# A change to a kernel

A Trainium2 kernel in raw Bass. Each change is traced through the code before it is run; then its result is given, and at the end why.

## The inputs

The reference program's inputs, by name, type and shape:

~~~text
L0_attn_x: float32 [8, 256, 128]
L0_attn_Wq: float32 [128, 128]
L0_attn_bq: float32 [128]
L0_attn_Wk: float32 [128, 128]
L0_attn_bk: float32 [128]
L0_attn_Wv: float32 [128, 128]
L0_attn_bv: float32 [128]
L0_attn_Wo: float32 [128, 128]
L0_attn_bo: float32 [128]
L0_ffn_wg: float32 [64, 128]
L0_ffn_shared_w1: float32 [768, 128]
L0_ffn_shared_w2: float32 [128, 384]
L0_ffn_expert_w1: float32 [64, 768, 128]
L0_ffn_expert_w2: float32 [64, 128, 384]
L1_attn_Wq: float32 [4, 128, 128]
L1_attn_bq: float32 [4, 128]
L1_attn_Wk: float32 [4, 128, 128]
L1_attn_bk: float32 [4, 128]
L1_attn_Wv: float32 [4, 128, 128]
L1_attn_bv: float32 [4, 128]
L1_attn_Wo: float32 [4, 128, 128]
L1_attn_bo: float32 [4, 128]
L1_attn_W1: float32 [4, 128, 512]
L1_attn_b1: float32 [4, 512]
L1_attn_W2: float32 [4, 512, 128]
L1_attn_b2: float32 [4, 128]
L1_attn_ln1_s: float32 [4, 128]
L1_attn_ln1_b: float32 [4, 128]
L1_attn_ln2_s: float32 [4, 128]
L1_attn_ln2_b: float32 [4, 128]
L1_attn_lnf_s: float32 [128]
L1_attn_lnf_b: float32 [128]
L1_ffn_w_router: float32 [128]
L1_ffn_w_block: float32 [128, 128]
~~~

## The kernel

This version passes the check below. Parts that the changes do not touch are left out, as marked.

~~~python
from contextlib import ExitStack
import numpy as np
import concourse.bass as bass
from concourse import mybir
ALU = mybir.AluOpType
ACT = mybir.ActivationFunctionType
AX = mybir.AxisListType
F32 = mybir.dt.float32
F16 = mybir.dt.float16
I32 = mybir.dt.int32
U32 = mybir.dt.uint32
P = 128
D = 128
# ... lines 14 to 16 left out
GT = 4
GROUP = GT * P
GROUPS = TOK // GROUP
HEADS, DH = 16, 8
NE, TOPK, CAP, FFN = 64, 8, 160, 384
FB = FFN // P
# ... lines 23 to 35 left out
C_ID = C_SEL + 32 * DH
# ... lines 37 to 73 left out
        self.eng, self.sem, self.n, self.off = eng, sem, 0, 0
# ... lines 75 to 87 left out
def program(nc, cst, xt0, xr0, l0w, l0p, l0r, bo0, l0s, ew, l1w, l1p, l1r, fin_r, mod_w, out):
    with ExitStack() as ctx:
# ... lines 90 to 92 left out
        def sem(name):
            if name not in sems:
                sems[name] = ctx.enter_context(nc.semaphore(name))
            return sems[name]
        bank = [ctx.enter_context(nc.psum_tensor(f"bank{i}", [P, 512], F32)) for i in range(8)]
        dispatch_dram = nc.dram_tensor("dispatch_rows", [TOK, ROUTED], F32).ap()
        returned_dram = nc.dram_tensor("returned_rows", [TOK * TOPK, D], F32).ap()
        C = sb("consts", [C_ALL])
        ident = C[:, C_ID:C_ID + P]
# ... lines 102 to 109 left out
        def carve(parts, at=0):
            made = {}
            for name, shape, dt in parts:
# ... lines 113 to 119 left out
                elif len(shape) == 3:
# ... lines 121 to 139 left out
        NORMS = {"first": (0, 0), "combine": (0, GROUPS), "final": (0, 2 * GROUPS),
# ... lines 141 to 152 left out
        hidden = sb("hidden", [3 * FB, GROUP])
# ... lines 154 to 156 left out
        token16 = hidden[:, 3 * FB - 1].bitcast(F16)
# ... lines 158 to 173 left out
        B = carve([("h", (GROUPS, GT, D), F32), ("ht", (GROUPS, GROUP), F32), ("q", (GROUPS, GROUP), F32),
# ... lines 175 to 185 left out
                  gates[:].rearrange("p i e -> p (i e)")[:, 0:RB * ROUTED], small[:, 0:RB * ROUTED]]
        got_at += [arena[:, TILES * RA * EG // 2 * q:TILES * RA * EG // 2 * q + RB * ROUTED] for q in range(GOT - 4)]
        got = [a.rearrange("p (b c) -> p b c", c=ROUTED) for a in got_at]
        E = {"back": x1t[:, 0:BACK * RB * D].rearrange("p (u b c) -> p u b c", u=BACK, b=RB)}
        flat_hidden = hidden[:].rearrange("p a n -> p (a n)")
        at = 0
        for name, shape in (("xt", (2, EG, RB * RA)), ("yt", (2, RB, P)), ("silu", (2, FB * CAP)), ("prod", (2, FB * CAP))):
            n = int(np.prod(shape))
            E[name] = flat_hidden[:, at:at + n].rearrange("p (u n) -> p u n", u=2)
            if len(shape) == 3:
# ... lines 196 to 201 stand in the diff
        def cols(buf, g):
            return buf[:, bass.ds(g * GROUP, GROUP)]
        def bank3(b, n=P):
            return bank[b][:, 0:GT * n].rearrange("p (i n) -> p i n", n=n)
        def norm_stats(v, ch, kind, n, g, src, shifted=False):
            s = 2 * NORMS[kind][0] + g % 2
            for i in range(GT):
                k = ch.did(v.bn_stats(stats[:, s, i, :], src[:, i, :]))
            ch.after(k)
            v.sem_inc(sem("steps"))
# ... lines 212 to 216 left out
            v.tensor_scalar(veps[:, s, :], mv[:, s, :, 1], EPS_LN, None, ALU.add).then_inc(
                sem(f"var{NORMS[kind][0]}_ready"), 1)
        def norm_rstd(pool, kind, n, g):
            which, before = NORMS[kind]
            s = 2 * which + g % 2
            pool.wait_ge(sem(f"var{which}_ready"), before + n + 1)
            pool.tensor_tensor(rstd[:, s, :], veps[:, s, :], minus_half[:], ALU.pow).then_inc(
                sem(f"rstd{which}_ready"), 1)
        def norm_shift(pool, kind, n, g):
            which, before = NORMS[kind]
            s = 2 * which + g % 2
            pool.wait_ge(sem(f"rstd{which}_ready"), before + n + 1)
            pool.tensor_tensor(shift[:, s, :], neg_mean[:, s, :], rstd[:, s, :], ALU.mult).then_inc(
                sem(SHIFTS[kind][0]), 1)
        def norm_apply_scalar(act, kind, n, g, src, dst, done):
            s = 2 * NORMS[kind][0] + g % 2
# ... lines 233 to 236 left out
            ins.then_inc(sem(done), 1)
        def norm_apply(v, kind, n, g, src, dst, done):
            which, before = NORMS[kind]
            s = 2 * which + g % 2
            v.wait_ge(sem(f"rstd{which}_ready"), before + n + 1)
# ... lines 242 to 244 left out
            ins.then_inc(sem(done), 1)
        LAG = 2
# ... lines 247 to 257 left out
        scores = flat_ring[:, at:at + 2 * GROUP].rearrange("p (s n) -> p s n", s=2)
# ... lines 259 to 278 left out
        own_s, place_s, chosen_m = (small[:, 800 + 16 * k:816 + 16 * k] for k in range(3))
        x2, state, plus = x1, shared, x1t[:].rearrange("p (i d) -> p i d", d=D)
# ... lines 281 to 334 left out
        def _(sp):
# ... lines 336 to 353 left out
            for g in range(GROUPS):
                sp.wait_ge(sem("x1_ready"), g + 1)
                sp.dma_start(rows[:, GT * g:GT * g + GT, 0:D], tiles(x1, g)).then_inc(sem("rows_out"), 16)
                if g:
                    sp.wait_ge(sem("gates_ready"), g)
                    sp.dma_start(rows[:, GT * (g - 1):GT * g, D:ROUTED], tiles(gates, g - 1)).then_inc(sem("rows_out"), 16)
            sp.wait_ge(sem("gates_ready"), GROUPS)
            sp.dma_start(rows[:, GT * (GROUPS - 1):, D:ROUTED], tiles(gates, GROUPS - 1)).then_inc(sem("rows_out"), 16)
# ... lines 362 to 388 left out
            for g in range(GROUPS):
                sp.wait_ge(sem("out_ready"), g + 1)
                sp.dma_start(tiles(out, g), B["h"][:, g]).then_inc(sem("out_done"), 16)
            sp.wait_ge(sem("out_done"), 16 * GROUPS)
        @block.tensor
        def _(pe):
            cum, ones = C[:, C_CUM:C_CUM + P], C[:, C_ONES:C_ONES + P]
            tile_of = lambda t: slice(P * t, P * t + P)
# ... lines 397 to 420 left out
            def sum_keys(g):
# ... lines 422 to 425 left out
                for t in range(GT):
                    if t % 2:
                        pe.matmul(to[:, tile_of(t)], A["kp"][:, g % 2, t - 1, :], ones, start=True, stop=False)
                    mm = pe.matmul(to[:, tile_of(t)], A["kp"][:, g % 2, t, :], cum, start=(t % 2 == 0), stop=True)
                mm.then_inc(sem("cum_mm"), 1)
            def sum_products(g, k):
# ... lines 432 to 438 left out
                for t in range(GT):
                    mm = pe.matmul(bank[3 + c % 3][:, tile_of(t)], A["kvp"][:, g % 2, t, P * e:P * e + P], cum,
# ... lines 441 to 451 left out
            def denominators(g):
# ... lines 453 to 457 left out
                for t in range(GT):
                    mm = pe.matmul(bank[0][:, HEADS * t:HEADS * t + HEADS],
                                   A["prod"][:, CUMS * g % 4, tile_of(t)], head, start=True, stop=True)
# ... lines 461 to 471 left out
            def add_state(g):
                pe.wait_ge(sem("kvm0_ready"), g + 1)
                for b in range(2):
                    pe.matmul(bank[6][:, tile_of(2 * b + 1)], A["kvm"][:, b, :], A["q"][:, g % 2, tile_of(2 * b + 1)],
                              start=False, stop=False)
            def turn_denominators(g):
                pe.wait_ge(sem("wide_ready"), g + 1)
                pe.wait_ge(sem("kvm0_ready"), g + 1)
                for t in range(GT):
                    mm = pe.transpose(bank[1][:, tile_of(t)], A["wide"][:, t, :], ident)
                mm.then_inc(sem("turned_den"), 1)
            def attention_out(g, to):
# ... lines 484 to 490 left out
                for t in range(GT):
                    mm = pe.matmul(bank[to][:, tile_of(t)], A["ant"][:, tile_of(t)], w0[:, W_O:W_O + P],
                                   start=True, stop=True)
                mm.then_inc(sem("wo_mm"), 1)
            def turn_x1(g):
# ... lines 496 to 498 left out
                elif g + 1 < GROUPS:
# ... lines 500 to 502 left out
                for t in range(GT):
                    mm = pe.transpose(bank[2][:, tile_of(t)], x1[:, GT * g + t, :], ident)
# ... lines 505 to 517 left out
            def ranks(g):
                if g == 0:
                    pe.wait_ge(sem("codes_ready"), 1)
                pe.wait_ge(sem("masks_ready"), g + 1)
                if g < GROUPS - 1:
                    pe.wait_ge(sem("xs_ready"), g + 2 if g < GROUPS - 2 else GROUPS - 1)
                else:
                    pe.wait_ge(sem("rank_read"), g)
                mask = R["mask"][:, GT * NE * g:GT * NE * g + GT * NE]
                wide = lambda row, n: row.unsqueeze(1).to_broadcast([P, n, NE])
                pe.matmul(bank[7][:, 0:GT * NE], tri16[:], mask, start=True, stop=False)
                if g:
                    pe.wait_ge(sem("carry_ready"), g)
                    pe.matmul(bank[7][:, 0:GT * NE], ones16[:], wide(carry[:, g % 2, :], GT), start=False, stop=False)
                for t in range(GT - 1):
                    mm = pe.matmul(bank[7][:, NE * (t + 1):NE * GT], ones16[:], wide(mask[:, NE * t:NE * t + NE], GT - 1 - t),
                                   start=False, stop=(t == GT - 2))
                mm.then_inc(sem("rank_mm"), 1)
            sw1, sw2 = sw[:, NE:NE + 2 * FFN], sw[:, NE + 2 * FFN:].rearrange("p (f d) -> p f d", d=D)
            def shared_hidden(g, f):
                m = FB * g + f
                if m == 0:
                    pe.wait_ge(sem("logits_ready"), GROUPS - 1)
                    pe.wait_ge(sem("x1t_ready"), GROUPS - 1)
                elif m < 3:
                    pe.wait_ge(sem("cum_read"), CUMS * GROUPS)
                    pe.wait_ge(sem("an_ready"), GROUPS)
                elif m == 4:
                    pe.wait_ge(sem("logits_ready"), GROUPS)
                    pe.wait_ge(sem("x1t_ready"), GROUPS)
                else:
                    pe.wait_ge(sem("hidden_ready"), m - 1 if m == 3 else m - 2)
                up, plain = hidden_banks(m)
                pe.matmul(bank[up][:], sw1[:, P * (FB + f):P * (FB + f) + P], cols(x1t, g), start=True, stop=True)
                pe.matmul(bank[plain][:], sw1[:, P * f:P * f + P], cols(x1t, g), start=True, stop=True).then_inc(
                    sem("hidden_mm"), 1)
            def shared_rows(g):
                pe.wait_ge(sem("hidden_ready"), (g + 1) * FB)
# ... lines 556 to 559 left out
                for t in range(GT):
                    for f in range(FB):
                        mm = pe.matmul(bank[7][:, P * t:P * t + P], hidden[:, FB * g + f, P * t:P * t + P],
                                       sw2[:, f, :], start=(f == 0), stop=(f == FB - 1))
# ... lines 564 to 567 left out
            for g in range(GROUPS):
# ... lines 569 to 576 left out
                if g >= 2:
                    ranks(g - 2)
# ... lines 579 to 583 left out
                    turn_x1(g - 1)
                sum_heads(g, 1)
                if g:
                    route_logits(g - 1)
                sum_products(g, 5)
                add_state(g)
                turn_denominators(g)
                sum_products(g, 6)
                sum_heads(g, 2)
                sum_products(g, 7)
# ... lines 594 to 605 stand in the diff
            def find_slots(call):
                if call >= 2:
                    pe.wait_ge(sem("slots_read"), call - 1)
                if call == 1:
                    pe.wait_ge(sem("hidden_ready"), 4)
                for k, q in enumerate(FOUND[call]):
                    pe.wait_ge(sem("one_hots_ready"), 2 * q + 2)
                    for u in range(2):
                        at = 2 * RB * EG * (2 * k + u)
                        lo = EG * (2 * q + u)
# ... lines 616 to 621 left out
            shared_hidden(1, 2)
# ... lines 623 to 626 left out
            def turn_inputs(Q, c):
# ... lines 628 to 631 left out
                else:
                    if Q >= 3:
                        pe.wait_ge(sem("back_read"), 2 * (Q - 3) + 2)
                    elif Q == 0:
                        pe.wait_ge(sem("slots_read"), len(FOUND) - 1)
                for k, b in enumerate(REST if c else FIRST):
                    mm = pe.transpose(bank[6 if c else 7][:, P * k:P * k + P], got[Q % GOT][:, b, 0:D], ident)
                return mm
            def turn_results(Q, c):
# ... lines 641 to 649 left out
                for k, b in enumerate(REST if c else FIRST):
                    mm = pe.transpose(bank[6 if c else 7][:, P * k:P * k + P], E["yt"][:, Q % 2, b, :], ident)
                return mm
            def expert_hidden(n):
                for part in (1, 0):
                    for f in range(FB):
                        mm = pe.matmul(bank[2 * (n % 2) + part][:, CAP * f:CAP * f + CAP],
                                       ring[:, n % RING, P * (FB * part + f):P * (FB * part + f) + P],
                                       E["xt"][:, n // EG % 2, n % EG, :], start=True, stop=True)
                return mm
            def expert_result(n):
# ... lines 661 to 663 left out
                for f in range(FB):
                    mm = pe.matmul(bank[4 + n % 2][:, 0:CAP], ring[:, n % RING, P * (2 * FB + f):P * (2 * FB + f) + P],
                                   E["prod"][:, n % 2, CAP * f:CAP * f + CAP], start=(f == 0), stop=(f == FB - 1))
# ... lines 667 to 670 left out
            for n in range(NE):
                Q, j = n // EG, n % EG
                if n >= LAG:
                    done = expert_result(n - LAG)
                if j == 0 and Q >= 2:
                    done = turn_results(Q - 2, 1)
                elif Q == NEG - 1 and j >= 2:
                    done = turn_results(Q - 1, j - 2)
                elif j in (1, 2) and Q < NEG - 1:
                    done = turn_inputs(Q + 1, j - 1)
                elif j == 3 and Q >= 1:
                    done = turn_results(Q - 1, 0)
                if n:
                    done.then_inc(sem("rows_mm"), 1)
# ... lines 685 to 692 left out
            def turn_late(g):
                for t in range(GT):
                    mm = pe.transpose(bank[4 + g % 2][:, tile_of(t)], x1[:, GT * g + t, :], ident)
                mm.then_inc(sem("turned_x1"), 1)
            def late_hidden(g, f):
                m = FB * g + f
                pe.wait_ge(sem("x1t_ready"), GROUPS + g - SOON + 1)
                if m < FB * SOON + 2:
# ... lines 701 to 703 left out
                pe.matmul(bank[2 * (m % 2) + 1][:], sw1[:, P * (FB + f):P * (FB + f) + P], B["ht"][:, g], start=True, stop=True)
                pe.matmul(bank[2 * (m % 2)][:], sw1[:, P * f:P * f + P], B["ht"][:, g], start=True, stop=True).then_inc(
                    sem("hidden_mm"), 1)
            def late_rows(g):
                pe.wait_ge(sem("hidden_ready"), (g + 1) * FB)
                for t in range(GT):
                    for f in range(FB):
                        mm = pe.matmul(bank[4 + g % 2][:, tile_of(t)], late[FB * (g - SOON) + f][:, tile_of(t)],
                                       sw2[:, f, :], start=(f == 0), stop=(f == FB - 1))
# ... lines 713 to 715 left out
            for f in range(FB):
                late_hidden(SOON, f)
            for f in range(FB):
# ... lines 719 to 721 left out
            def turn(src, b, done):
                for t in range(GT):
                    mm = pe.transpose(bank[b][:, P * t:P * t + P], src[:, t, :], ident)
                mm.then_inc(sem(done), 1)
            def turn_norm1(n, k, g):
# ... lines 727 to 729 left out
                turn(B["h"][:, g], 0, "turned1")
            def project(n, k, g, l):
# ... lines 732 to 735 left out
                elif k:
                    pe.wait_ge(sem("mid_ready"), n)
                pe.matmul(bank[2][:], w_qkv[:, 0:P], B["ht"][:, g], start=True, stop=True).then_inc(sem("q1_mm"), 1)
                if k >= GROUPS - 1:
                    pe.wait_ge(sem("relu_ready"), FFB * (n - 2))
                elif k == 2:
                    pe.wait_ge(sem("relu_ready"), 2)
                elif k == 0:
                    pe.wait_ge(sem("base_ready"), SOON + 1)
                for h in range(2):
                    for t in range(2):
                        mm = pe.matmul(bank[3 + h][:, 2 * D * t:2 * D * t + 2 * D],
                                       B["ht"][:, g, P * (2 * h + t):P * (2 * h + t) + P], w_qkv[:, P:3 * P],
                                       start=True, stop=True)
                    mm.then_inc(sem("kv1_mm"), 1)
            def sum_kv(n, k, g):
# ... lines 752 to 754 left out
                elif k >= 2:
# ... lines 756 to 768 left out
            def turn_attention(n, k, g):
# ... lines 770 to 772 left out
                turn(B["h"][:, g], 1, "turned2")
            def output(n, k, g, l):
# ... lines 775 to 778 left out
                elif k < ITEMS - 1:
# ... lines 780 to 782 left out
                for t in range(GT):
                    mm = pe.matmul(bank[2][:, P * t:P * t + P], B["ht"][:, g, P * t:P * t + P], w_o,
                                   start=True, stop=True)
                mm.then_inc(sem("out1_mm"), 1)
            def turn_norm2(n, k, g):
# ... lines 788 to 790 left out
                elif k < ITEMS - 2:
# ... lines 792 to 794 left out
                turn(B["h"][:, g], 0, "turned3")
            def up(n, k, g, l):
                pe.wait_ge(sem("xt_then_up_in"), 16 * (l + 2))
                pe.wait_ge(sem("h2t_ready"), n + 1)
                for f in range(FFB):
                    if k >= ITEMS - 2 and (f < 2 or k == ITEMS - 1):
                        pe.wait_ge(sem("relu_ready"), FFB * (n - 1) + f + 1)
                    elif f == 0:
                        pe.wait_ge(sem("z_ready"), 2 * (n + (3 if k else 2)))
                    elif f == 2:
                        pe.wait_ge(sem("an1_ready"), n + 2)
                    pe.matmul(bank[(3, 4, 6, 7)[f]][:], w_up[:, P * f:P * f + P], B["ht"][:, g], start=True,
                              stop=True).then_inc(sem("up_mm"), 1)
            def down(n, k, g, l):
                pe.wait_ge(sem("sw_then_down_in"), 16 * (l + 2))
                pe.wait_ge(sem("relu_ready"), FFB * (n + 1))
                if k < ITEMS - 2:
                    pe.wait_ge(sem("kvm_ready"), n + 3)
                else:
                    pe.wait_ge(sem("x_ready"), GROUPS + n)
                for t in range(GT):
                    for f in range(FFB):
                        mm = pe.matmul(bank[5][:, P * t:P * t + P],
                                       B["relu"][:, g % 2, f, P * t:P * t + P], w_down[:, P * f:P * f + P],
                                       start=(f == 0), stop=(f == FFB - 1))
# ... lines 820 to 830 stand in the diff
                    pe.wait_ge(sem("mid_ready"), ITEMS)
                else:
                    pe.wait_ge(sem("scores_ready"), g)
                pe.wait_ge(sem("x3t_ready"), g + 1)
                pe.matmul(bank[2][:], mod_sb[:, 0:P], B["ht"][:, g], start=True, stop=True).then_inc(
# ... lines 836 to 844 stand in the diff
                else:
                    pe.wait_ge(sem("h2t_ready"), ITEMS)
                for t in range(GT):
                    mm = pe.matmul(bank[0][:, P * t:P * t + P], B["ht"][:, g, P * t:P * t + P], mod_sb[:, P:2 * P],
                                   start=True, stop=True)
                mm.then_inc(sem("block_mm"), 1)
            def slot(t, k, l):
                g = k % GROUPS
                sum_kv(t - 1, k - 1, (g - 1) % GROUPS)
                turn_norm1(t, k, g)
# ... lines 855 to 861 left out
            def tail():
# ... lines 863 to 868 left out
                output(last, last, g, LAYERS - 1)
                up(last - 1, last - 1, g - 1, LAYERS - 1)
                down(last - 1, last - 1, g - 1, LAYERS - 1)
                turn_x3(0)
                turn_norm2(last, last, g)
                score(0)
                up(last, last, g, LAYERS - 1)
                own_scores(0)
                down(last, last, g, LAYERS - 1)
                transform(0)
# ... lines 879 to 890 stand in the diff
                for k in range(TOPK):
                    mm = pe.matmul(bank[b][:, tile_of(t)], ident, spare[i][:, D * k:D * k + D], start=(k == 0),
                                   stop=(k == TOPK - 1))
                mm.then_inc(sem("rows_summed"), 1)
            def fill():
                sum_rows(3, 0, 3)
                sum_rows(GT + 2, 6, 2)
                sum_rows(GT + 3, 6, 3)
                sum_rows(2 * GT, 1, 0)
                sum_rows(2 * GT + 1, 1, 1)
# ... lines 901 to 924 left out
        def _(act):
# ... lines 926 to 936 left out
            def widen_denominators(g):
# ... lines 938 to 940 left out
                act.activation(A["wide"].rearrange("p i (e h) -> p i e h", h=HEADS),
                               rden[:, g % 2].rearrange("p (i h) -> p i h", h=HEADS).unsqueeze(2).to_broadcast(
                                   [P, GT, DH, HEADS]), ACT.Copy).then_inc(sem("wide_ready"), 1)
            def keep_denominators(g):
# ... lines 945 to 947 left out
                act.activation(A["inv"], bank[1][:], ACT.Copy).then_inc(sem("inv_den_ready"), 1)
            def keep_x1t(g):
                act.wait_ge(sem("turned_x1"), g + 1)
                act.activation(cols(x1t, g), bank[2][:], ACT.Copy).then_inc(sem("x1t_ready"), 1)
            def keep_logits(g):
                act.wait_ge(sem("logits_mm"), g + 1)
                act.activation(tiles(logits, g), bank3(0, NE), ACT.Copy).then_inc(sem("logits_ready"), 1)
            def exp_gates(g):
# ... lines 956 to 960 left out
                act.activation(tiles(best_exp, g), tiles(best_exp, g), ACT.Exp).then_inc(sem("best_exp_ready"), 1)
            def scale_gates(g):
                act.wait_ge(sem("inv_sum_ready"), g + 1)
                act.wait_ge(sem("gates_exp"), g + 1)
                for i in range(GT * g, GT * g + GT):
                    ins = act.activation(gates[:, i, :], gates[:, i, :], ACT.Copy, scale=inv_sum[:, i:i + 1])
                ins.then_inc(sem("gates_ready"), 1)
            def keep_high_bits(g):
                act.wait_ge(sem("b_index"), g + 1)
                act.activation(group_of(bi16, g), group_of(logits_i, g), ACT.Copy).then_inc(sem("bi_ready"), 1)
# ... lines 971 to 973 left out
            def keep_shared(g):
                act.wait_ge(sem("shared_mm"), g + 1)
                act.activation(tiles_at(shared, g), bank3(7), ACT.Copy).then_inc(sem("shared_ready"), 1)
            act.wait_ge(sem("l0p_then_mod_in"), 32)
            parts_of_q(0)
            act.wait_ge(sem("minus_one_ready"), 1)
            exp_of_k(0)
            act.wait_ge(sem("first_consts_in"), 16)
            for made, at, n in ((tri16, C_TRI, P), (ones16, C_ONES, P), (a_code, C_A, RA * EG)):
                ins = act.activation(made[:], C[:, at:at + n], ACT.Copy)
            ins.then_inc(sem("codes_ready"), 1)
            for g in range(GROUPS):
                if g + 1 < GROUPS:
                    parts_of_q(g + 1)
# ... lines 988 to 1001 stand in the diff
                    act.activation(b_code[:].rearrange("p (b q e) -> p b q e", b=RB, e=EG),
                                   C[:, C_B:C_B + RB * EG].rearrange("p (b e) -> p b e", e=EG).unsqueeze(2).to_broadcast(
                                       [P, RB, NEG, EG]), ACT.Copy)
                    act.activation(token16.rearrange("p (i e) -> p i e", e=NE),
                                   C[:, C_TOK:C_TOK + TILES].unsqueeze(2).to_broadcast([P, TILES, NE]),
                                   ACT.Copy).then_inc(sem("codes_ready"), 1)
            shared_silu(0)
# ... lines 1009 to 1016 stand in the diff
            shared_silu(2)
            shared_silu(3)
            shared_silu(4)
            keep_shared(0)
            shared_silu(5)
            keep_shared(1)
            def silu_of(n):
                if n >= 2:
                    act.wait_ge(sem("prod_g_ready"), n - 1)
                act.activation(E["silu"][:, n % 2, :], bank[2 * (n % 2) + 1][:, 0:FB * CAP], ACT.Silu).then_inc(
                    sem("silu_ready"), 1)
            def keep_result(n):
                act.activation(E["yt"][:, n // EG % 2].rearrange("p b (a e) -> p b a e", e=EG)[:, :, :, n % EG],
                               bank[4 + n % 2][:, 0:CAP].rearrange("p (b a) -> p b a", a=RA), ACT.Copy).then_inc(
# ... lines 1031 to 1038 left out
            for g in range(SOON, GROUPS):
                act.wait_ge(sem("turned_x1"), GROUPS + g - SOON + 1)
                act.activation(B["ht"][:, g], bank[4 + g % 2][:], ACT.Copy).then_inc(sem("x1t_ready"), 1)
            for m in range(FB * SOON, FB * GROUPS):
                act.wait_ge(sem("hidden_mm"), m + 1)
                act.activation(late[m - FB * SOON], bank[2 * (m % 2) + 1][:], ACT.Silu).then_inc(sem("hidden_read"), 1)
            def norm1_columns(n, g, l):
                act.wait_ge(sem("turned1"), n + 1)
                act.sem_inc(sem("steps"))
                act.activation(B["ht"][:, g], bank[0][:], ACT.Identity, bias=layer_col(l, 2),
                               scale=layer_col(l, 1)).then_inc(sem("ht_ready"), 1)
            def exp_q(n, k, g, l):
# ... lines 1051 to 1053 left out
                act.sem_inc(sem("steps"))
# ... lines 1055 to 1062 left out
            def attention_columns(n, g):
                act.wait_ge(sem("turned2"), n + 1)
                act.activation(B["ht"][:, g], bank[1][:], ACT.Copy).then_inc(sem("at_ready"), 1)
            def norm2_columns(n, g, l):
                act.wait_ge(sem("turned3"), n + 1)
                act.sem_inc(sem("steps"))
                act.activation(B["ht"][:, g], bank[0][:], ACT.Identity, bias=layer_col(l, 4),
                               scale=layer_col(l, 3)).then_inc(sem("h2t_ready"), 1)
            def relus(n, g, l, which=range(FFB)):
                for f in which:
                    act.wait_ge(sem("up_mm"), FFB * n + f + 1)
                    act.sem_inc(sem("steps"))
                    act.activation(B["relu"][:, g % 2, f], bank[(3, 4, 6, 7)[f]][:], ACT.Relu,
                                   bias=layer_col(l, 5 + f)).then_inc(sem("relu_ready"), 1)
            def apply_second(g):
# ... lines 1078 to 1084 stand in the diff
                act.wait_ge(sem("q_mm_then_score_mm"), GROUPS + g + 1)
# ... lines 1086 to 1092 stand in the diff
                               ACT.Gelu_apprx_tanh).then_inc(sem("gelu_ready"), 1)
            def twice(g):
                act.activation(B["kp"][:, g], tiles(state, g), ACT.Copy, scale=2.0).then_inc(sem("twice_ready"), 1)
            def slot(t, k, l):
                g = k % GROUPS
                if item(k, 0):
                    norm1_columns(t, g, layer_of(l, k, 0))
                    exp_q(t, k, g, layer_of(l, k, 0))
                if item(k, 1):
                    attention_columns(t - 1, (g - 1) % GROUPS)
# ... lines 1103 to 1141 left out
            def begin_x(g):
                norm_apply_scalar(act, "combine", g, g, B["h"][:, g], tiles(x2, g), "x2_ready")
            def apply_norm1(g):
                norm_apply_scalar(act, "norm1", g, g, tiles(state, g), B["h"][:, g], "h1_ready")
# ... lines 1146 to 1170 left out
        def _(pool):
# ... lines 1172 to 1185 left out
            def add_bias(g):
# ... lines 1187 to 1189 left out
                pool.tensor_tensor(tiles(xr, g), tiles(xr, g), bo_bc[:].unsqueeze(1).to_broadcast([P, GT, D]),
                                   ALU.add).then_inc(sem("xr_ready"), 1)
# ... lines 1192 to 1246 left out
            def add_bo(n, g, l):
                pool.wait_ge(sem("h1_ready"), n + 1)
                pool.sem_inc(sem("steps"))
                pool.tensor_tensor(tiles(plus, g), tiles(state, g), row_of(l, 2), ALU.add).then_inc(sem("plus_bo"), 1)
            def add_b2(n, g, l):
                pool.wait_ge(sem("mid_ready"), n + 1)
                pool.sem_inc(sem("steps"))
                pool.tensor_tensor(tiles(plus, g), tiles(state, g), row_of(l, 3), ALU.add).then_inc(sem("plus_b2"), 1)
# ... lines 1255 to 1281 left out
                if k == ITEMS - 1:
                    norm_rstd(pool, "final", 0, 0)
                    add_last_bias(3)
            def add_last_bias(g):
                pool.wait_ge(sem("xr_then_fin_in"), 32)
                pool.wait_ge(sem("x_ready"), g + 1)
                pool.tensor_tensor(tiles(x2, g), tiles(x2, g), fin_rows[:, D:2 * D].unsqueeze(1).to_broadcast([P, GT, D]),
                                   ALU.add).then_inc(sem("plus_lnf"), 1)
            def scale_shift(kind, done, f):
                if f >= 2:
# ... lines 1292 to 1301 stand in the diff
                add_b2(last - 1, g - 1, LAYERS - 1)
                scale_shift("second", "x3_ready", 0)
                norm_rstd(pool, "norm2", last, g)
                add_b2(last, g, LAYERS - 1)
                norm_rstd(pool, "final", 1, 1)
# ... lines 1307 to 1320 stand in the diff
            pipeline(pool, fill, slot, tail)
        @block.vector
        def _(v):
            ch = Chain(v, sem("vector_step"))
            v.wait_ge(sem("l0p_then_mod_in"), 32)
            ch.after(ch.did(v.tensor_scalar(kv_bias[:, 0:D], kv_bias[:, 0:D], 1.0, None, ALU.add)))
            def add_kv_bias(g):
                if g >= 2:
                    v.wait_ge(sem("kvp_ready"), products_done(g - 2, 1))
                    v.wait_ge(sem("state0_mm"), g - 1)
                for h in range(2):
                    v.wait_ge(sem("kv_mm"), 2 * g + h + 1)
                    v.tensor_tensor(A["z"][:, g % 2, 2 * h:2 * h + 2, :],
                                    bank[1 + h][:].rearrange("p (i n) -> p i n", i=2),
                                    kv_bias[:].unsqueeze(1).to_broadcast([P, 2, 2 * D]), ALU.add).then_inc(
                        sem("z0_ready"), 1)
            def query(g):
# ... lines 1338 to 1340 left out
                v.scalar_tensor_tensor(A["q"][:, g % 2], A["eq"], 1.0, A["rq"], ALU.min, ALU.add).then_inc(
# ... lines 1342 to 1375 left out
            def first_residual(g):
# ... lines 1377 to 1380 left out
                v.tensor_tensor(A["xs"], bank3(7 if g < GROUPS - 1 else 1), tiles(xr, g), ALU.add).then_inc(sem("xs_ready"), 1)
                v.wait_ge(sem("xs_ready"), g + 1)
                norm_stats(v, ch, "first", g, g, A["xs"])
            def best_of(g):
# ... lines 1385 to 1388 left out
                v.tensor_scalar(minus_top[:, GT * g:GT * g + GT], tiles(best8, g)[:, :, 0], -1.0, None, ALU.mult)
                v.tensor_tensor(tiles(best_exp, g), tiles(best8, g), tiles(best8, g)[:, :, 0:1].to_broadcast([P, GT, TOPK]),
# ... lines 1391 to 1397 left out
            def places_of(g):
# ... lines 1399 to 1402 left out
                v.tensor_tensor_scan(group_of(place16, g), new_token[:], mask, 0.0, ALU.mult, ALU.add)
                if g < GROUPS - 1:
                    if g >= 2:
                        v.wait_ge(sem("rank_mm"), g)
                    ch.after(ch.did(v.tensor_reduce(taken, mask.rearrange("p (i e) -> p e i", i=GT), AX.X, ALU.add)))
                    if g:
                        ins = v.tensor_tensor(carry[:, (g + 1) % 2, :], taken, carry[:, g % 2, :], ALU.add)
# ... lines 1410 to 1412 left out
            def invert_sums(g):
                v.wait_ge(sem("best_exp_ready"), g + 1)
                ch.after(ch.did(v.tensor_reduce(top_sum[:, GT * g:GT * g + GT], tiles(best_exp, g), AX.X, ALU.add)))
# ... lines 1416 to 1419 left out
            def split_ranks(g):
# ... lines 1421 to 1424 left out
                v.scalar_tensor_tensor(group_of(logits_i, g), bank[7][:, 0:GT * NE], -float(BIAS), group_of(R["mask"], g),
                                       ALU.add, ALU.mult).then_inc(sem("rank_read"), 1)
# ... lines 1427 to 1502 left out
            def indices(call):
# ... lines 1504 to 1510 left out
                ch.after(ch.did(v.tensor_reduce(slots[:, qs].rearrange("p g t b -> p g (t b)"), picked[:, 0:n], AX.X,
                                                ALU.add)))
                tok1, place1 = slots[:, qs, 0, :], slots[:, qs, 1, :]
                t8, pad = (index_parts[:, h, 0:n] for h in range(2))
                v.tensor_scalar(gather_all[:, qs], tok1, -1.0, 0.0, ALU.add, ALU.max)
                v.scalar_tensor_tensor(t8, tok1, float(TOPK), place1, ALU.mult, ALU.add)
                ch.after(ch.did(v.tensor_scalar(pad, tok1, 0.0, float(SKIP + TOPK + 1), ALU.is_equal, ALU.mult)))
                v.scalar_tensor_tensor(scatter_all[:, qs], t8, -float(TOPK + 1), pad, ALU.add, ALU.add).then_inc(
# ... lines 1519 to 1558 left out
            def gates_of(Q):
# ... lines 1560 to 1562 left out
                v.tensor_reduce(slot_gate[:, Q, :], picked_gate[:], AX.X, ALU.add).then_inc(sem("slot_gate_ready"), 1)
            def product(n):
                v.wait_ge(sem("silu_ready"), n + 1)
                v.tensor_tensor(E["prod"][:, n % 2, :], bank[2 * (n % 2)][:, 0:FB * CAP], E["silu"][:, n % 2, :],
# ... lines 1567 to 1582 left out
            for n in range(NE):
# ... lines 1584 to 1588 left out
                elif Q == NEG - 1 and j >= 2:
                    rows_back(Q - 1, j - 2)
                elif j in (1, 2) and Q < NEG - 1:
                    columns_of(Q + 1, j - 1)
                elif j == 3 and Q >= 1:
# ... lines 1594 to 1600 left out
            def add_base(g):
                if g < SOON:
                    v.wait_ge(sem("shared_ready"), g + 1)
                    rows = tiles(shared, g)
                else:
                    v.wait_ge(sem("shared_mm"), g + 1)
                    rows = bank3(4 + g % 2)
                v.tensor_tensor(tiles(shared, g), rows, tiles(x1, g), ALU.add).then_inc(sem("base_ready"), 1)
            def late_product(m):
                v.wait_ge(sem("hidden_read"), m + 1)
                v.tensor_tensor(late[m - FB * SOON], bank[2 * (m % 2)][:], late[m - FB * SOON], ALU.mult).then_inc(
# ... lines 1612 to 1614 left out
            for m in range(FB * SOON, FB * GROUPS):
# ... lines 1616 to 1621 left out
            def add_rows(g, first, count):
                rows = spare_rows(g, first, count)
                for width in (4 * D, 2 * D):
                    ch.after(ch.did(v.tensor_tensor(rows[:, :, 0:width], rows[:, :, 0:width],
                                                    rows[:, :, width:2 * width], ALU.add)))
                return ch.did(v.tensor_tensor(H[:, g, first:first + count, :], rows[:, :, 0:D], rows[:, :, D:2 * D], ALU.add))
# ... lines 1628 to 1631 left out
            def add_to_base(g, first, count, rows):
                return ch.did(v.tensor_tensor(H[:, g, first:first + count], rows,
                                              tiles(shared, g)[:, first:first + count], ALU.add))
            def collect_first(k):
# ... lines 1636 to 1639 left out
                ch.after(add_to_base(0, 3, 1, bank3(0)[:, 3:4]))
                norm_stats(v, ch, "combine", 0, 0, H[:, 0])
            def collect_second(k):
# ... lines 1643 to 1646 left out
                ch.after(add_to_base(1, 2, 2, bank3(6)[:, 2:4]))
                norm_stats(v, ch, "combine", 1, 1, H[:, 1], shifted=True)
            def collect_third():
                v.wait_ge(sem("base_ready"), 3)
                v.wait_ge(sem("rows_summed"), 7)
                return add_to_base(2, 0, GT, bank3(1))
            def collect_fourth():
                v.wait_ge(sem("base_ready"), 4)
                v.wait_ge(sem("rows_summed"), 11)
                return add_to_base(3, 0, GT, bank3(1))
# ... lines 1657 to 1659 left out
            def begin_state(g):
                if g == 0:
                    norm_apply(v, "combine", g, g, H[:, g], tiles(x2, g), "x2_ready")
                v.wait_ge(sem("x2_ready"), g + 1)
                for h in range(2):
                    ins = v.scalar_tensor_tensor(state[:, GT * g + 2 * h:GT * g + 2 * h + 2, :],
                                                 x2[:, GT * g + 2 * h:GT * g + 2 * h + 2, :], root_d, pe_rows,
                                                 ALU.mult, ALU.add)
                ins.then_inc(sem("x_ready"), 1)
            def features(n, g, l):
                for h in range(2):
                    v.wait_ge(sem("kv1_mm"), 2 * n + h + 1)
                    v.tensor_tensor(zrow(g)[:, 2 * h:2 * h + 2, 0:2 * D],
                                    bank[3 + h][:].rearrange("p (i n) -> p i n", i=2),
                                    lrows[:, bass.ds(l, 1), 0:2 * D].to_broadcast([P, 2, 2 * D]), ALU.add).then_inc(
# ... lines 1675 to 1677 left out
                v.scalar_tensor_tensor(B["q"][:, g], bank[2][:], bq_up[:, bass.ds(l, 1)], B["eq"][:, g % 2], ALU.add,
# ... lines 1679 to 1690 left out
            def divide(n, g):
# ... lines 1692 to 1694 left out
                for h in range(2):
                    k = ch.did(v.tensor_scalar(den1[:, s, 2 * h:2 * h + 2, :], parts[h][:, :, D:D + HEADS],
                                               EPS_ATTN, None, ALU.add))
# ... lines 1698 to 1705 left out
            def residual1(n, g):
                v.wait_ge(sem("out1_mm"), n + 1)
                v.wait_ge(sem("plus_bo"), n + 1)
                v.tensor_tensor(tiles(state, g), bank3(2), tiles(plus, g), ALU.add).then_inc(sem("mid_ready"), 1)
            def residual2(n, g):
                v.wait_ge(sem("down_mm"), n + 1)
                v.wait_ge(sem("plus_b2"), n + 1)
                v.tensor_tensor(tiles(state, g), bank3(5), tiles(plus, g), ALU.add).then_inc(sem("x_ready"), 1)
            def stats_final(f):
                v.wait_ge(sem("x_ready"), ITEMS + f + 1)
                norm_stats(v, ch, "final", f, f, tiles(state, f))
            def scale_final(g):
                b = 2 * NORMS["final"][0] + g % 2
                if g == 0:
                    v.wait_ge(sem("xr_then_fin_in"), 32)
                for t in range(GT):
                    k = ch.did(v.scalar_tensor_tensor(H[:, g, t, :], tiles(state, g)[:, t, :], mv[:, b, t, 0:1],
                                                      fin_rows[:, 0:D], ALU.subtract, ALU.mult))
                return k
            def shift_final(g, scaled):
                b = 2 * NORMS["final"][0] + g % 2
                v.wait_ge(sem("rstd0_ready"), NORMS["final"][1] + g + 1)
                v.wait_ge(sem("plus_lnf"), g + 1)
                ch.after(scaled)
                for t in range(GT):
                    k = ch.did(v.scalar_tensor_tensor(H[:, g, t, :], H[:, g, t, :], rstd[:, b, t:t + 1],
                                                      tiles(x2, g)[:, t, :], ALU.mult, ALU.add))
# ... lines 1733 to 1740 left out
            def choose(g):
                v.wait_ge(sem("own_ready"), g + 1)
                for t in range(GT):
                    i = GT * g + t
                    k = ch.did(v.scalar_tensor_tensor(junk[:, SEQ * t:SEQ * t + SEQ],
                                                      scores[:, g % 2, SEQ * (t // 2):SEQ * (t // 2 + 1)],
                                                      own_s[:, i:i + 1], before[:, t % 2, :], ALU.subtract, ALU.is_gt,
                                                      accum_out=place_s[:, i:i + 1]))
                ch.after(k)
                gs = slice(GT * g, GT * g + GT)
                v.tensor_scalar(chosen_m[:, gs], place_s[:, gs], float(KEEP), None, ALU.is_lt).then_inc(sem("chosen"), 1)
            def blend(g):
                v.wait_ge(sem("processed_ready"), g + 1)
                v.wait_ge(sem("twice_ready"), g + 1)
# ... lines 1755 to 1761 stand in the diff
                                                 gl[:, t, :]))
                ch.after(k)
                norm_stats(v, ch, "last", g, g, B["kp"][:, g])
            def stats_norm1(n, g, shifted=False):
                v.wait_ge(sem("x_ready"), n + 1)
                norm_stats(v, ch, "norm1", n, g, tiles(state, g), shifted)
            def apply_norm1(n, g):
                norm_apply(v, "norm1", n, g, tiles(state, g), H[:, g], "h1_ready")
            def apply_norm2(n, g):
                norm_apply(v, "norm2", n, g, tiles(state, g), H[:, g], "h2_ready")
            def fill():
                add_base(SOON)
                add_tiles(0, 0, 2)
# ... lines 1775 to 1806 left out
            def slot(t, k, l):
# ... lines 1808 to 1814 left out
                residual2(t - 3, (g - 3) % GROUPS)
# ... lines 1816 to 1822 left out
            def stats_norm2(n, g):
                v.wait_ge(sem("mid_ready"), n + 1)
                norm_stats(v, ch, "norm2", n, g, tiles(state, g))
            def tail():
# ... lines 1827 to 1830 left out
                norm_apply(v, "norm2", last - 1, g - 1, tiles(state, g - 1), H[:, g - 1], "h2_ready")
                shifted = shift_final(0, scale_final(0))
                stats_second(0, shifted)
                residual2(last - 2, g - 2)
                residual1(last, g)
                stats_norm2(last, g)
                stats_final(1)
                norm_apply(v, "norm2", last, g, tiles(state, g), H[:, g], "h2_ready")
                shifted = shift_final(1, scale_final(1))
                residual2(last - 1, g - 1)
                stats_second(1, shifted)
# ... lines 1842 to 1849 stand in the diff
                blend(0)
                for f in range(1, GROUPS):
                    choose(f)
                    blend(f)
            for u in range(BACK):
                v.wait_ge(sem(f"scattered{u}"), 16 * RB * len(range(u, NEG, BACK)))
            for g in range(GROUPS):
                v.memset(zrow(g)[:, :, 2 * D:Z], 1.0)
            v.wait_ge(sem("cols_in"), 16)
            v.wait_ge(sem("rows_in"), 16)
            v.tensor_scalar(bq_up[:], layer_cols[:, :, 0], 1.0, None, ALU.add)
            ch.after(ch.did(v.tensor_scalar(lrows[:, :, 0:D], lrows[:, :, 0:D], 1.0, None, ALU.add)))
# ... lines 1862 to 1868 left out
def pack(inputs):
# ... lines 1870 to 1875 left out
    sw2 = a["L0_ffn_shared_w2"].T.reshape(FB, P, D).transpose(1, 0, 2).reshape(P, FB * D)
    w1 = a["L0_ffn_expert_w1"].transpose(0, 2, 1)
    w2 = a["L0_ffn_expert_w2"].transpose(0, 2, 1).reshape(NE, FB, P, D).transpose(0, 2, 1, 3).reshape(NE, P, FB * D)
# ... lines 1879 to 1909 left out
~~~

## The check

Each version is built for the chip and then run in the instruction-level simulator with its race detector on. The run must end, and the outputs must be finite and agree with the reference within bounds. A version can fail by a data race, a semaphore race, a deadlock, NaN or inf, wrong values, a read of memory that it has not written, or a refusal by the build. The simulator fills memory that was never written with NaN and refuses most reads of bytes that still belong to an earlier tile.

## Change 1, to the kernel above

~~~diff
--- before.py
+++ after.py
@@ -196,6 +196,8 @@
                 E[name] = E[name].rearrange("p u (a b) -> p u a b", a=shape[1])
             at += n
         assert at <= 3 * FB * GROUP
+        def own_bank(g):
+            return 7 if g else 1
         block = ctx.enter_context(nc.Block())
         def tiles(buf, g):
             return buf[:, GT * g:GT * (g + 1)]
@@ -594,12 +596,13 @@
                 sum_heads(g, 3)
             ranks(GROUPS - 2)
             attention_out(GROUPS - 1, 1)
-            for f in range(FB):
-                shared_hidden(0, f)
+            shared_hidden(0, 0)
+            shared_hidden(0, 1)
             turn_x1(GROUPS - 1)
             route_logits(GROUPS - 1)
+            shared_hidden(0, 2)
+            ranks(GROUPS - 1)
             shared_hidden(1, 0)
-            ranks(GROUPS - 1)
             shared_hidden(1, 1)
             a16 = R["a"]
             b16 = R["b"].rearrange("p b (i e) -> p b i e", e=NE)
@@ -820,11 +823,11 @@
                 mm.then_inc(sem("down_mm"), 1)
             def turn_x3(g):
                 pe.wait_ge(sem("x3_ready"), g + 1)
-                if g:
-                    pe.wait_ge(sem("own_ready"), g)
-                else:
+                if g == 0:
                     pe.wait_ge(sem("at_ready"), ITEMS)
-                turn(state[:, GT * g:GT * g + GT], 1, "turned_x3")
+                elif g >= 2:
+                    pe.wait_ge(sem("x3t_ready"), g - 1)
+                turn(state[:, GT * g:GT * g + GT], (1, 6)[g % 2], "turned_x3")
             def score(g):
                 if g == 0:
                     pe.wait_ge(sem("l0p_then_mod_in"), 48)
@@ -836,9 +839,18 @@
                     sem("q_mm_then_score_mm"), 1)
             def own_scores(g):
                 pe.wait_ge(sem("scores_ready"), g + 1)
-                for t in range(GT):
-                    mm = pe.transpose(bank[1][:, tile_of(t)], scores[:, g % 2, tile_of(t)], ident)
+                if g:
+                    pe.wait_ge(sem("own_ready"), g)
+                for t in range(GT):
+                    mm = pe.transpose(bank[own_bank(g)][:, tile_of(t)], scores[:, g % 2, tile_of(t)], ident)
                 mm.then_inc(sem("own_mm"), 1)
+            def sum_processed(g):
+                if g >= 2:
+                    pe.wait_ge(sem(f"var{NORMS['last'][0]}_ready"), NORMS["last"][1] + g - 1)
+                for part, done in ((tiles(state, g).rearrange("p i d -> p (i d)"), "x3_ready"), (B["q"][:, g], "gelu_ready")):
+                    pe.wait_ge(sem(done), g + 1)
+                    mm = pe.matmul(bank[3 + g % 2][:], ident, part, start=(done == "x3_ready"), stop=(done == "gelu_ready"))
+                mm.then_inc(sem("processed_ready"), 1)
             def transform(g):
                 if g:
                     pe.wait_ge(sem("gelu_ready"), g)
@@ -879,12 +891,15 @@
                 for f in (1, 2):
                     turn_x3(f)
                     score(f)
+                    sum_processed(f - 1)
                     transform(f)
                     own_scores(f)
                 turn_x3(3)
                 score(3)
+                sum_processed(2)
                 own_scores(3)
                 transform(3)
+                sum_processed(3)
             def sum_rows(i, b, t):
                 landed, count = returned_in(i)
                 pe.wait_ge(landed, count)
@@ -988,14 +1003,16 @@
                     exp_of_k(g + 1)
                 if g:
                     norm_apply_scalar(act, "first", g - 1, g - 1, A["xs"], tiles(x1, g - 1), "x1_ready")
+                if g >= 2:
+                    scale_gates(g - 2)
                 widen_denominators(g)
                 if g:
                     keep_x1t(g - 1)
+                if g >= 2:
+                    keep_high_bits(g - 2)
+                if g:
                     keep_logits(g - 1)
                 keep_denominators(g)
-                if g >= 2:
-                    scale_gates(g - 2)
-                    keep_high_bits(g - 2)
                 if g:
                     exp_gates(g - 1)
                 if g == 1:
@@ -1009,8 +1026,8 @@
             shared_silu(1)
             norm_apply_scalar(act, "first", GROUPS - 1, GROUPS - 1, A["xs"], tiles(x1, GROUPS - 1), "x1_ready")
             keep_x1t(GROUPS - 1)
+            scale_gates(GROUPS - 2)
             keep_logits(GROUPS - 1)
-            scale_gates(GROUPS - 2)
             keep_high_bits(GROUPS - 2)
             exp_gates(GROUPS - 1)
             scale_gates(GROUPS - 1)
@@ -1078,7 +1095,7 @@
                 norm_apply_scalar(act, "second", g, g, B["h"][:, g], tiles(state, g), "x3_ready")
             def keep_x3t(g):
                 act.wait_ge(sem("turned_x3"), g + 1)
-                act.activation(B["ht"][:, g], bank[1][:], ACT.Copy).then_inc(sem("x3t_ready"), 1)
+                act.activation(B["ht"][:, g], bank[(1, 6)[g % 2]][:], ACT.Copy).then_inc(sem("x3t_ready"), 1)
             def keep_scores(g):
                 if g >= 2:
                     act.wait_ge(sem("chosen"), g - 1)
@@ -1086,7 +1103,7 @@
                 act.activation(scores[:, g % 2], bank[2][:], ACT.Copy).then_inc(sem("scores_ready"), 1)
             def keep_own(g):
                 act.wait_ge(sem("own_mm"), g + 1)
-                act.activation(own_s[:, GT * g:GT * g + GT], bank3(1)[:, :, 0], ACT.Copy).then_inc(sem("own_ready"), 1)
+                act.activation(own_s[:, GT * g:GT * g + GT], bank3(own_bank(g))[:, :, 0], ACT.Copy).then_inc(sem("own_ready"), 1)
             def gelu(g):
                 act.wait_ge(sem("block_mm"), g + 1)
                 act.activation(B["q"][:, g].rearrange("p (i d) -> p i d", d=D), bank3(0),
@@ -1292,10 +1309,6 @@
                     pool.wait_ge(sem(done), f - 1)
                 norm_rstd(pool, kind, f, f)
                 norm_shift(pool, kind, f, f)
-            def add_x3(f):
-                pool.wait_ge(sem("gelu_ready"), f + 1)
-                pool.tensor_tensor(B["q"][:, f], B["q"][:, f], tiles(state, f).rearrange("p i d -> p (i d)"),
-                                   ALU.add).then_inc(sem("processed_ready"), 1)
             def tail():
                 last, g = ITEMS - 1, GROUPS - 1
                 norm_rstd(pool, "norm2", last - 1, g - 1)
@@ -1307,14 +1320,10 @@
                 scale_shift("second", "x3_ready", 1)
                 norm_rstd(pool, "final", 2, 2)
                 scale_shift("second", "x3_ready", 2)
-                add_x3(0)
                 norm_rstd(pool, "final", 3, 3)
                 scale_shift("second", "x3_ready", 3)
-                add_x3(1)
                 scale_shift("last", "out_ready", 0)
-                add_x3(2)
                 scale_shift("last", "out_ready", 1)
-                add_x3(3)
                 scale_shift("last", "out_ready", 2)
                 scale_shift("last", "out_ready", 3)
             pool.wait_ge(sem("rows_in"), 16)
@@ -1755,7 +1764,7 @@
                 v.wait_ge(sem("chosen"), g + 1)
                 if g >= 2:
                     v.wait_ge(sem("shift_last"), g - 1)
-                gl = B["q"][:, g].rearrange("p (i d) -> p i d", d=D)
+                gl = bank3(3 + g % 2)
                 for t in range(GT):
                     i = GT * g + t
                     k = ch.did(v.copy_predicated(B["kp"][:, g, t, :], chosen_m[:, i:i + 1].bitcast(U32).to_broadcast([P, D]),
@@ -1842,8 +1851,8 @@
                 stats_final(2)
                 shifted = shift_final(2, scale_final(2))
                 stats_second(2, shifted)
+                residual2(last, g)
                 choose(0)
-                residual2(last, g)
                 stats_final(3)
                 shifted = shift_final(3, scale_final(3))
                 stats_second(3, shifted)
~~~

### Trace

1. The hunks, in order.
- `own_bank(g)`: bank 1 for g=0, bank 7 otherwise.
- PE front end: `shared_hidden(0, 2)` moves behind `route_logits(3)`, and `ranks(3)` moves ahead of `shared_hidden(1, 0)`.
- `turn_x3`: banks 1, 6, 1, 6. Its `own_ready` wait is replaced by `x3t_ready >= g-1` for g>=2.
- `own_scores`: new bank, and a wait `own_ready >= g`. New `sum_processed` uses banks 3 and 4 and increments `processed_ready`.
- PE tail: four `sum_processed` calls are added.
- ACT: `scale_gates` and `keep_high_bits` are issued earlier; `keep_x3t` and `keep_own` read the new banks.
- Pool: `add_x3` and its four calls are removed.
- Vector: `blend` reads `bank3(3 + g % 2)`; `residual2(last, g)` moves ahead of `choose(0)`.

2. PE front end: can the late m=2 starve anybody? ACT issues `shared_silu(0)`, `shared_silu(1)`, the apply of group 3, `keep_x1t(3)`, `scale_gates(2)`, `keep_logits(3)`, and only later `shared_silu(2)`. The first two need `hidden_mm` 1 and 2, which PE still issues before `turn_x1(3)`. `turn_x1(3)` cannot need the product of m=2, because its silu sits behind `keep_x1t(3)` on ACT in the old order too. m=2 itself waits `cum_read` and `an_ready`, both complete without it. No circle appears here.

3. `ranks(3)` now runs before m=3. It writes bank 7 and waits `masks_ready` 4, `rank_read` 3 and `carry_ready` 3. `rank_read` 3 means `split_ranks(2)` has read bank 7, so the write is safe. Could the mask of group 3 need m=3? It needs logits 3, whose ACT copy precedes `shared_silu(2)`. Only a vector order that puts the product of m=3 before the masks of group 3 would close a circle. That vector order is left out, so a small risk remains.

4. ACT gates. In trip g=2 the order is now apply(1), `scale_gates(0)`, `widen_denominators(2)`, `keep_x1t(1)`, `keep_high_bits(0)`, `keep_logits(1)`, `keep_denominators(2)`. `scale_gates(0)` waits `inv_sum_ready` 1 and `gates_exp` 1. The former comes from `invert_sums(0)`, which needs `best_exp_ready` 1 from the end of ACT trip 1, already issued. A hang needs vector to put `invert_sums(0)` behind work on `inv_den_ready` 3.
`keep_high_bits(0)` waits `b_index` 1, which follows `ranks(0)`. PE issues `ranks(0)` in trip 2 before `turn_x1(1)` and `route_logits(1)`, so PE agrees with the new order. A hang needs vector to take `best_of(1)` before `split_ranks(0)`. In the tail, `scale_gates(2)` passes `keep_logits(3)` but `keep_high_bits(2)` does not. The vector loop is left out, so this is unresolved rather than a finding.

5. Bank 1 in the tail. Writes from `turn_x3(0)` on: `turn_x3(0)`, `own_scores(0)`, `turn_x3(2)`. Between the first two, `own_scores(0)` waits `scores_ready` 1, which follows `score(0)`, which waits `x3t_ready` 1; ACT has read the bank. Does `turn_x3(2)` overrun `keep_own(0)`, given that it now waits `x3t_ready >= 1` and no longer `own_ready`? PE issues `own_scores(1)` in the f=1 trip, before `turn_x3(2)`, and that executes `pe.wait_ge(sem("own_ready"), g)` with g=1. The removed order is therefore recovered by that line.

6. Banks 6 and 7. `turn_x3(1)` writes bank 6 after `down(last)`, which waited `relu_ready >= FFB * (n + 1)`, so all four reads of the last up banks 3, 4, 6, 7 are complete. `turn_x3(3)` waits `x3t_ready` 2, the read of `turn_x3(1)`. Bank 7 takes own scores 1, 2, 3; calls 2 and 3 wait `own_ready` 2 and 3. Readers index with the same functions, `(1, 6)[g % 2]` and `own_bank(g)`. Matched.

7. Banks 3 and 4. `sum_processed(0)` and `(1)` come after `down(last)`, so the relu reads are over. For g=2 the wait is `before + 1` on the last-norm variance semaphore. `norm_rstd` waits `before + n + 1` for group n, so the value means group 0. That increment comes after `blend(0)`: `ch.after(k)` precedes `norm_stats`. For g=3 the value is `before + 2`, meaning group 1 and bank 4. PE cannot overwrite a bank that vector still reads, and the PSUM collision hazard of the Trainium skill's PSUM page is met by these waits.

8. Values and operands. The first matmul has `start=True` on `tiles(state, g)`, the second has `stop=True` on `B["q"][:, g]`; both stream 512 fp32 columns against `ident`. The group fills exactly one bank, and its two matmuls are consecutive, so no other group clears the bits the PSUM page describes. The waits `x3_ready` g+1 and `gelu_ready` g+1 cover both operands. The result is state plus gelu, as `add_x3` made. `copy_predicated` now has one PSUM tensor input with an SBUF mask and output, within the one-PSUM-input rule. The view is [P, 4, 128], the old `gl` shape.

9. Tail circles. `sum_processed(0)` needs `gelu_ready` 1 and `sum_processed(1)` needs 2, the same values `transform(1)` and `transform(2)` wait for at once afterwards. `sum_processed(2)` is new in position: it needs `gelu_ready` 3 and `blend(0)` before `own_scores(3)`.
`blend(0)` needs `processed_ready` 1, `chosen` 1 and `twice_ready` 1. `keep_scores(3)` already waits `chosen` 2, and `choose(1)` is behind `blend(0)`, so ACT must issue `twice(0)` before `keep_scores(3)`. `choose(1)` needs `own_ready` 2 from `own_scores(1)`, already issued.
Whether ACT issues `gelu(2)` before `keep_own(3)` lies in left-out lines. `transform(2)` precedes `own_scores(2)` on PE, which makes that order natural but does not prove it.
`sum_processed(3)` needs `blend(1)`, whose inputs are `sum_processed(1)`, `twice(1)` and group 1 scores. That closes.

10. Vector move: `residual2(last, g)` waits the last `down_mm` and the last `plus_b2`. `down(last)` waits `x_ready` of `GROUPS + last`, supplied by `residual2(last - 1, g - 1)`, which is earlier on vector. ACT first needs `chosen` in `keep_scores(2)`, so nothing for `down(last)` waits on `choose(0)`. It closes.

11. Pool removals: `add_x3` carried only the `gelu_ready` wait and the old `processed_ready` increment. The printed waiter, `blend`, now gets four increments from PE, one per group, from one engine. The pool sequence otherwise loses waits only, and later `scale_shift` calls still wait on their own variance and shift semaphores.

12. Weighing. The riskiest new memory access is `turn_x3(2)` into bank 1, closed by the `own_ready` wait in `own_scores(1)`; the rewrites of banks 3 and 4 are closed by the variance wait. No printed line shows a race or a wrong sum. What remains is a possible hang from the moved ACT gate work, or from `sum_processed(2)` ahead of `own_scores(3)`, against issue orders that are left out. The forecast is a pass, with deadlock as the main alternative.

Verdict before the run: it passes the check (chance of passing: 70 in 100).

### Result

The version passed the check. It also gave the right result on a Trainium2 chip.

## Why change 1 passed

A near version failed with a data race:

~~~text
PsumBankConflict: PSUM bank conflict (core 0): PE WRITE(bank3) and the earlier DVE READ(bank3) both use PSUM bank 3, partitions 0-31, and nothing orders them: the earlier instruction is DVE instruction #1253 and engine PE is only synchronized with DVE instructions through #1249.
Prior Instruction I-6694 : DVE CopyPredicated out=[dt.float32@arena_set+10640:[[22528, 128], [1, 128]]] in=[dt.uint32@small_set+835:[[1024, 128], [0, 128]], dt.float32@bank3_set+384:[[512, 128], [1, 128]]]  update:S[vector_step]++1
[cut]
~~~

From that version to this one:

~~~diff
--- before.py
+++ after.py
@@ -597,10 +597,11 @@
             ranks(GROUPS - 2)
             attention_out(GROUPS - 1, 1)
-            for f in range(FB):
-                shared_hidden(0, f)
+            shared_hidden(0, 0)
+            shared_hidden(0, 1)
             turn_x1(GROUPS - 1)
             route_logits(GROUPS - 1)
+            shared_hidden(0, 2)
+            ranks(GROUPS - 1)
             shared_hidden(1, 0)
-            ranks(GROUPS - 1)
             shared_hidden(1, 1)
             a16 = R["a"]
@@ -846,5 +847,5 @@
             def sum_processed(g):
                 if g >= 2:
-                    pe.wait_ge(sem("processed_read"), g - 1)
+                    pe.wait_ge(sem(f"var{NORMS['last'][0]}_ready"), NORMS["last"][1] + g - 1)
                 for part, done in ((tiles(state, g).rearrange("p i d -> p (i d)"), "x3_ready"), (B["q"][:, g], "gelu_ready")):
                     pe.wait_ge(sem(done), g + 1)
@@ -1003,12 +1004,14 @@
                 if g:
                     norm_apply_scalar(act, "first", g - 1, g - 1, A["xs"], tiles(x1, g - 1), "x1_ready")
+                if g >= 2:
+                    scale_gates(g - 2)
                 widen_denominators(g)
                 if g:
                     keep_x1t(g - 1)
+                if g >= 2:
+                    keep_high_bits(g - 2)
+                if g:
                     keep_logits(g - 1)
                 keep_denominators(g)
-                if g >= 2:
-                    scale_gates(g - 2)
-                    keep_high_bits(g - 2)
                 if g:
                     exp_gates(g - 1)
@@ -1024,6 +1027,6 @@
             norm_apply_scalar(act, "first", GROUPS - 1, GROUPS - 1, A["xs"], tiles(x1, GROUPS - 1), "x1_ready")
             keep_x1t(GROUPS - 1)
+            scale_gates(GROUPS - 2)
             keep_logits(GROUPS - 1)
-            scale_gates(GROUPS - 2)
             keep_high_bits(GROUPS - 2)
             exp_gates(GROUPS - 1)
@@ -1767,5 +1770,4 @@
                     k = ch.did(v.copy_predicated(B["kp"][:, g, t, :], chosen_m[:, i:i + 1].bitcast(U32).to_broadcast([P, D]),
                                                  gl[:, t, :]))
-                v.sem_inc(sem("processed_read"))
                 ch.after(k)
                 norm_stats(v, ch, "last", g, g, B["kp"][:, g])
~~~

The easiest place to break is bank 3, used by `sum_processed(0)` and again by `sum_processed(2)`. The second write must come after all four copies of `blend(0)`, which read `gl = bank3(3 + g % 2)`.

The near version waited on `processed_read`, raised by a bare `v.sem_inc(sem("processed_read"))` placed before `ch.after(k)`. The Trainium skill's PSUM page says that a sequencer-only increment can fire once earlier instructions are dispatched, before they complete. The message shows that gap: PE writes bank 3 while synchronized only through DVE #1249, and the unfinished read is CopyPredicated #1253. Its bank offset 384 is the t=3 slice; its mask offset 835 is column 3 of `chosen_m`, which starts at 832, so the reader is `blend(0)`, and the next PE write to bank 3 is `sum_processed(2)`.

The passing version waits for `NORMS["last"][1] + g - 1` on the last norm's variance semaphore. For g=2 that is base + 1, group 0's count. `ch.after(k)` stands before `norm_stats`, and the increment is attached to the `veps` `tensor_scalar` at its end. So the count follows the completed copies. For g=3, base + 2 protects bank 4 after `blend(1)`.

The deciding rule is the PSUM page's; the counts come from the code. The version also gave the right result on a chip.

The trace in hindsight. The forecast was right; step 7 decided it.

Step 3: "Only a vector order that puts the product of m=3 before the masks of group 3" is false: `ranks(3)` also waits `rank_read` 3, so that product ahead of `split_ranks(2)` would hang too.

Step 4: "behind work on inv_den_ready 3" is too narrow: `scale_gates(0)` also passed `widen_denominators(2)`, `keep_x1t(1)` and `keep_logits(1)`, so `invert_sums(0)` behind `best_of(1)` would hang. Likewise `keep_high_bits(0)` also passed `keep_denominators(2)`, not just `keep_logits(1)`.

Step 11: "variance and shift semaphores" is false: `norm_shift` waits `rstd{which}_ready` and increments the shift semaphore.

Steps 3, 4 and 9 left orders to unprinted lines; the pass settles that none hangs.

To carry over. When a PSUM bank is handed back to PE after a run of vector reads, check that the awaited increment hangs on the last read itself, on an engine instruction ordered after its completion or on a drain behind it, not on a bare `sem_inc` issued behind it with neither a wait for that read nor an explicit drain between.
